# A change to a kernel

A Trainium2 kernel in raw Bass. Each change is traced through the code before it is run; then its result is given, and at the end why.

## The reference

~~~python
import numpy as np
import jax
import jax.numpy as jnp
def _softmax(x, axis=-1):
    return jax.nn.softmax(x, axis=axis)
def _gelu(x):
    return jax.nn.gelu(x, approximate=True)
def _silu(x):
    return jax.nn.silu(x)
def _sigmoid(x):
    return jax.nn.sigmoid(x)
def _layernorm(x, axis=-1, eps=1e-05):
    m = jnp.mean(x, axis=axis, keepdims=True)
    v = jnp.var(x, axis=axis, keepdims=True)
    return (x - m) / jnp.sqrt(v + eps)
def _scatter_add(tgt, idx, src, axis=0):
    return tgt.at[idx].add(src)
def _segment_sum(src, seg, n):
    return jax.ops.segment_sum(src, seg, n)
kernel_name = 'mk_adj_resnorm_d1_adj_r2_bf0363'
def setup_inputs(seed: int=0):
    np.random.seed(seed)
    _w = jnp.asarray
    def _rec_inputs():
        import jax
        import jax.numpy as jnp
        _gk = jax.random.key(seed)
        x = -0.000929 + 1 * jax.random.normal(jax.random.fold_in(_gk, 1), (8192, 128), jnp.float32)
        _a = jax.random.bernoulli(jax.random.fold_in(_gk, 2), 0.000244141, (8192, 8192))
        adj = _a.astype(jnp.int32)
        return (x, adj)
    x, adj = _rec_inputs()
    def _L0_gnn_setup():
        import jax, jax.numpy as jnp
        import numpy as np
        N = 4096
        D_IN = 128
        D_OUT = 128
        ALPHA = 0.2
        NEG = -9000000000000000.0
        key = jax.random.key(seed)
        k1, k2, k3, k4 = jax.random.split(key, 4)
        input = jax.random.normal(k1, (N, D_IN), dtype=jnp.float32)
        adj = jax.random.randint(k2, (N, N), 0, 2, dtype=jnp.int32)
        lim_w = 1.414 * np.sqrt(6.0 / (D_IN + D_OUT))
        W = jax.random.uniform(k3, (D_IN, D_OUT), jnp.float32, -lim_w, lim_w)
        lim_a = 1.414 * np.sqrt(6.0 / (2 * D_OUT + 1))
        a = jax.random.uniform(k4, (2 * D_OUT, 1), jnp.float32, -lim_a, lim_a)
        return {'input': input, 'adj': adj, 'W': W, 'a': a}
    _L0_gnn_all = _L0_gnn_setup()
    _L0_gnn_in = {k: v for k, v in _L0_gnn_all.items() if k in ('W', 'a')}
    del _L0_gnn_all
    return {'x': x, 'adj': adj, 'L0_gnn_W': _L0_gnn_in['W'], 'L0_gnn_a': _L0_gnn_in['a']}
def reference(x, adj, L0_gnn_W, L0_gnn_a):
    import jax
    import jax.numpy as jnp
    def _L0_gnn_ref(input, adj, W, a):
        import jax, jax.numpy as jnp
        import numpy as np
        N = 4096
        D_IN = 128
        D_OUT = 128
        ALPHA = 0.2
        NEG = -9000000000000000.0
        h = input @ W
        a1 = a[:D_OUT, 0]
        a2 = a[D_OUT:, 0]
        e = (h @ a1)[:, None] + (h @ a2)[None, :]
        e = jnp.where(e > 0, e, ALPHA * e)
        e = jnp.where(adj > 0, e, NEG)
        attention = jax.nn.softmax(e, axis=1)
        h_prime = attention @ h
        return jax.nn.elu(h_prime)
    x = _layernorm(x + _L0_gnn_ref(x, adj, L0_gnn_W, L0_gnn_a), axis=-1)
    return x
_drawn_inputs = setup_inputs
def setup_inputs(seed=0):
    import zlib
    import numpy as np
    out = dict(_drawn_inputs(seed))
    spreads = {}
    factors = {}
    for name, (base, spread) in spreads.items():
        noise = np.random.default_rng([zlib.crc32(name.encode()), seed]).standard_normal(out[name].shape)
        drawn = base * np.exp(spread * noise) if base else spread * noise
        out[name] = jnp.asarray(drawn.astype(out[name].dtype))
    for name, factor in factors.items():
        out[name] = (out[name] * factor).astype(out[name].dtype)
    return out
~~~

## The kernel

This version passes the check below. Parts that the changes do not touch are left out, as marked.

~~~python
from contextlib import ExitStack
import concourse.bass as bass
from concourse import mybir
SLOTS = 10
CHUNKS = 5
NEG = -9000000000000000.0
ALPHA = 0.2
EPS = 1e-5
class Steps:
    def __init__(self, eng, sem):
        self.eng, self.sem, self.n = eng, sem, 0
    def after(self, instruction):
        self.n += 1
        instruction.then_inc(self.sem, 1)
        self.eng.wait_ge(self.sem, self.n)
def hold(eng, sem, value, spare):
    eng.wait_ge(sem, value)
    eng.sem_inc(spare, 1)
def graph_attention(nc, x, adj, W, a, out):
    fp32, i32, u32, bf16 = mybir.dt.float32, mybir.dt.int32, mybir.dt.uint32, mybir.dt.bfloat16
    ACT, ALU, AX = mybir.ActivationFunctionType, mybir.AluOpType, mybir.AxisListType
    N, D = x.shape
    P = 128
    assert D == P and adj.shape[0] == N and adj.shape[1] == N
    TILES = N // P
    HALF = N // 2
    BITS = 8
    FOLD = HALF // BITS
    assert FOLD == 512
    PAIR = 2
    GROUPS = 2
    BODY = PAIR * GROUPS
    BODIES = TILES // BODY
    HALVES = 2 * BODY
    LOAD_SLOTS = 4
    LOW_ONE = 2.0 ** -133
    UNIT = 2.0 ** -23
    PEELS = 2
    EXP_BITS = 0x7f800000
    FIRST_EXP = 127 + 9
    COL_0 = FOLD * (FIRST_EXP + BITS - 1) + HALF
    NO_CODE = COL_0 - N - FOLD
    EDGES = CHUNKS * P // PAIR
    def pieces(t):
        for c in range(CHUNKS):
            lo, hi = max(c * P, t * EDGES), min((c + 1) * P, (t + 1) * EDGES)
            if lo < hi:
                yield c, lo - c * P, hi - c * P, lo - t * EDGES
    SPANS = [[piece[0] for piece in pieces(t)] for t in range(PAIR)]
    SPAN = len(SPANS[0])
    assert all(len(span) == SPAN for span in SPANS)
    CODES = 16
    SENT = CODES + 2
    ROW_COL, START_COL = CODES, CODES + 1
    adj_tiles = adj.rearrange("(t p) c -> t p c", p=P)
    out_tiles = out.rearrange("(t p) c -> p t c", p=P)
    x_tiles = x.rearrange("(t p) c -> p t c", p=P)
    with ExitStack() as stack:
        sb = lambda name, shape, dt: stack.enter_context(nc.sbuf_tensor(name, shape, dt))
        ps = lambda name, shape, dt: stack.enter_context(nc.psum_tensor(name, shape, dt))
        sem = lambda name: stack.enter_context(nc.semaphore(name))
        x_sb = sb("x_sb", [P, TILES, D], fp32)
        adj_sb = sb("adj_sb", [P, LOAD_SLOTS, HALF], i32)
        adj_low = adj_sb[:].bitcast(bf16).rearrange("p s (c two) -> p s c two", two=2)
# ... lines 65 to 67 left out
        bit_ident = sb("bit_ident", [P, BITS, P], bf16)
# ... lines 69 to 76 left out
        before = sb("before", [P, P], fp32)
# ... lines 78 to 92 left out
        minus_half = sb("minus_half", [P, PAIR], fp32)
# ... lines 94 to 140 left out
        empty_diag = sb("empty_diag", [P, GROUPS, PAIR, P], fp32)
        z_one = sb("z_one", [P, PAIR, D], fp32)
        z_exp = sb("z_exp", [P, GROUPS, PAIR, D], fp32)
        elu = sb("elu", [P, PAIR, D], fp32)
        stats = sb("stats", [P, PAIR, 6], fp32)
        mean_var = sb("mean_var", [P, GROUPS, PAIR, 2], fp32)
        var_eps = sb("var_eps", [P, PAIR], fp32)
        guess_i = sb("guess_i", [P, PAIR], i32)
        rstd = sb("rstd", [P, GROUPS, PAIR], fp32)
        scaled_mean = sb("scaled_mean", [P, PAIR], fp32)
        shift = sb("shift", [P, GROUPS, PAIR], fp32)
        late_var = sb("late_var", [P, GROUPS, PAIR], fp32)
        newton = sb("newton", [P, PAIR], fp32)
        newton2 = sb("newton2", [P, PAIR], fp32)
        n_bad_f = sb("n_bad_f", [P, 1], fp32)
        n_bad = sb("n_bad", [1, 1], i32)
        key = sb("key", [P, TILES], fp32)
        key_max = sb("key_max", [P, 1], fp32)
        this_key = sb("this_key", [1, 1], fp32)
        this_row = sb("this_row", [1, 1], i32)
        key_bc = sb("key_bc", [P, 1], fp32)
        adj_row = sb("adj_row", [TILES, P], i32)
        x_row = sb("x_row", [1, D], fp32)
        t_all = sb("t_all", [P, TILES], fp32)
        x_dot = sb("x_dot", [1, D], fp32)
# ... lines 166 to 185 left out
        r_out = sb("r_out", [1, D], fp32)
        fold = ps("fold", [P, LOAD_SLOTS, FOLD], fp32)
        small = ps("small", [P, 512], fp32)
        x_att_ps = ps("x_att_ps", [P, PAIR, 256], fp32)
        h_ps = ps("h_ps", [P, PAIR, 256], fp32)
        misc = ps("misc", [P, 512], fp32)
        starts_ps = misc[:, 160:160 + PAIR]
        edge_in_ps = small[:, 64:64 + CHUNKS * SENT].rearrange("p (c k) -> p c k", k=SENT)
        t_row_ps = misc[:, 192:192 + PAIR * SLOTS].rearrange("p (t k) -> p t k", k=SLOTS)
        share_ps = small[:, 256:256 + CHUNKS * SLOTS].rearrange("p (c k) -> p c k", k=SLOTS)
        x_loaded = [sem(f"x_loaded{q}") for q in range(4)]
        weights_loaded = sem("weights_loaded")
        loaded = [sem(f"loaded{s}") for s in range(LOAD_SLOTS)]
        gathered = [sem(f"gathered{g}") for g in range(GROUPS)]
        out_stored = sem("out_stored")
        x_again = sem("x_again")
        iotas_ready = sem("iotas_ready")
        v_const = sem("v_const")
        consts_ready = sem("consts_ready")
        w_turned = sem("w_turned")
        wt_ready = sem("wt_ready")
        wa_made = sem("wa_made")
        x_summed = sem("x_summed")
        x_mean_ready = sem("x_mean_ready")
        nb_cleared = sem("nb_cleared")
        squared = sem("squared")
        folded = sem("folded")
        picked = sem("picked")
        listed = sem("listed")
        v_step = sem("v_step")
# ... lines 216 to 257 left out
        sp_spare, pool_spare, act_spare, pe_spare, dve_spare = [
            sem(f"{e}_spare") for e in ("sp", "pool", "act", "pe", "dve")]
        def stage(i, g, k):
            j, place = i - (k - g + 1) // GROUPS, (g - k) % GROUPS
            return None if isinstance(j, int) and not 0 <= j < BODIES else (j, place)
        def steps(eng, step):
            for n in range(3 * GROUPS):
                step(n // GROUPS, n % GROUPS)
            with eng.Fori(3, BODIES - 1) as i:
                for g in range(GROUPS):
                    step(i, g)
        STORES = [(0, 12), (12, 24), (24, GROUPS * BODIES - 5)] + [(GROUPS * BODIES - k, GROUPS * BODIES - k + 1)
                                                                   for k in (5, 4, 3)]
        x_back = adj_sb[:, 2:4, :].bitcast(fp32).rearrange("p s (t c) -> p (s t) c", c=D)
        final = (BODIES - 1, GROUPS - 1)
        back1, back2, back3, back4, back5 = (stage(*final, k) for k in range(1, 6))
        is_final = lambda j, g: isinstance(j, int) and (j, g) == final
        is_late = lambda j, g: isinstance(j, int) and (j, g) in (back1, final)
        in_pair = lambda bank: bank.rearrange("p (t c) -> p t c", c=256)
        h_of = lambda j, g: in_pair(fold[:, g, :]) if is_late(j, g) else h_ps
        x_att_of = lambda j, g: in_pair(fold[:, 2, :]) if is_final(j, g) else x_att_ps
        tiles_of = lambda j, g: bass.ds(j * BODY + g * PAIR, PAIR)
        nb_of = lambda j, g: nb[:, GROUPS if is_final(j, g) else g, :, :]
        first = lambda j: isinstance(j, int) and j == 0
        count = lambda j, g: j * GROUPS + (g + 1)
        landings = lambda i, h: i * (16 * HALVES // LOAD_SLOTS) + 16 * (h // LOAD_SLOTS + 1)
        def edges_to_rows(eng, j, g):
            hold(eng, edge_in_ready, count(j, g), pool_spare if eng is nc.gpsimd else dve_spare)
            for t in range(PAIR):
                for k, c in enumerate(SPANS[t]):
                    last_one = eng.tensor_scalar(edge_row[:, g, t, k, :], row_iota[:, t * P:(t + 1) * P],
                                                 edge_in[:, c, ROW_COL:ROW_COL + 1], None, ALU.is_equal)
            last_one.then_inc(edge_row_made, 1)
        def spread_weights(eng, j, g):
            spare = pool_spare if eng is nc.gpsimd else dve_spare
            hold(eng, edge_w_ready, count(j, g), spare)
            if not (first(j) and g == 0):
                hold(eng, summed, count(j, g) - 1, spare)
            for t in range(PAIR):
                for k, c in enumerate(SPANS[t]):
                    if eng is nc.vector:
                        last_one = eng.tensor_scalar(spread[:, t, k, :], edge_row[:, g, t, k, :], edge_w[:, c:c + 1],
                                                     None, ALU.mult)
                if eng is nc.gpsimd:
                    mine = edge_w[:, SPANS[t][0]:SPANS[t][0] + SPAN]
                    last_one = eng.tensor_tensor(spread[:, t, :, :], edge_row[:, g, t, :, :],
                                                 mine.unsqueeze(2).to_broadcast([P, SPAN, P]), ALU.mult)
            last_one.then_inc(spread_ready, 1)
        with nc.Block() as block:
            @block.sync
            def _(sp):
                Q = TILES // 4
                def step(i, g):
                    for h in range(g * 2 * PAIR, (g + 1) * 2 * PAIR):
                        if not (first(i) and h < LOAD_SLOTS):
                            sp.wait_ge(squared, i * HALVES + (h + 1 - LOAD_SLOTS))
                            sp.wait_ge(folded, i * HALVES + (h + 1 - LOAD_SLOTS))
                        tile = adj_tiles[bass.ds(i * BODY + h // 2, 1), :, (h % 2) * HALF:(h % 2 + 1) * HALF]
                        nc.sync.dma_start(adj_sb[:, h % LOAD_SLOTS, :], tile.rearrange("o p c -> (o p) c")
                                          ).then_inc(loaded[h % LOAD_SLOTS], 16)
                    if first(i) and g == 0:
                        for q in range(4):
                            nc.sync.dma_start(x_sb[:, q * Q:(q + 1) * Q, :],
                                              x_tiles[:, q * Q:(q + 1) * Q, :]).then_inc(x_loaded[q], 16)
                steps(sp, step)
                step(*back1)
                step(*final)
                for lo, hi in STORES:
                    sp.wait_ge(scaled, hi)
                    nc.sync.dma_start(out_tiles[:, lo * PAIR:hi * PAIR, :], x_sb[:, lo * PAIR:hi * PAIR, :]
                                      ).then_inc(out_stored, 16)
                for k, (j, g) in enumerate((back1, final)):
                    sp.wait_ge(late_scaled, k + 1)
                    nc.sync.dma_start(out_tiles[:, tiles_of(j, g), :], x_sb[:, tiles_of(j, g), :]
                                      ).then_inc(out_stored, 16)
                sp.wait_ge(out_stored, 16 * (len(STORES) + 2))
                sp.wait_ge(n_bad_ready, 1)
                n = sp.value_load(n_bad[0:1, 0:1], min_val=0, max_val=N)
                with sp.If(n > 0):
                    nc.sync.dma_start(x_back, x_tiles).then_inc(x_again, 16)
                    sp.wait_ge(x_again, 16)
                    with sp.Fori(0, n) as r:
                        hold(sp, row_picked, r + 1, sp_spare)
                        row = sp.value_load(this_row[0:1, 0:1], min_val=0, max_val=N - 1)
                        nc.sync.dma_start(adj_row[:], adj[bass.ds(row, 1), :].rearrange(
                            "o (c q) -> (o c) q", q=P)).then_inc(row_loaded, 16)
                        nc.sync.dma_start(x_row[:], x[bass.ds(row, 1), :]).then_inc(row_loaded, 16)
                        hold(sp, row_done, r + 1, sp_spare)
                        nc.sync.dma_start(out[bass.ds(row, 1), :], r_out[:]).then_inc(row_stored, 16)
                        hold(sp, row_stored, (r + 1) * 16, sp_spare)
            @block.gpsimd
            def _(pool):
                nc.gpsimd.iota(offset[:], pattern=[[1, P]], base=0, channel_multiplier=-1).then_inc(iotas_ready, 1)
                nc.gpsimd.iota(half_base[:].rearrange("p (t h) s -> p t h s", h=2),
                               pattern=[[0, PAIR], [-HALF, 2], [0, 8]], base=HALF,
                               channel_multiplier=0).then_inc(iotas_ready, 1)
                nc.gpsimd.iota(col_int[:], pattern=[[1, FOLD]], base=-FOLD // 2, channel_multiplier=0
                               ).then_inc(iotas_ready, 1)
                nc.gpsimd.iota(row_id[:], pattern=[[P, TILES]], base=1, channel_multiplier=1).then_inc(iotas_ready, 1)
                nc.gpsimd.iota(edge_iota[:], pattern=[[EDGES, PAIR], [1, EDGES]], base=0, channel_multiplier=0
                               ).then_inc(iotas_ready, 1)
                nc.gpsimd.iota(edge_less_slot[:], pattern=[[P, CHUNKS], [-1, SLOTS]], base=0, channel_multiplier=1
                               ).then_inc(iotas_ready, 1)
                nc.gpsimd.iota(row_iota[:], pattern=[[1, PAIR * P]], base=1, channel_multiplier=0).then_inc(iotas_ready, 1)
                nc.gpsimd.memset(nb[:], 0.0).then_inc(nb_cleared, 1)
                pool.wait_ge(consts_ready, 1)
                pool.wait_ge(nb_cleared, 1)
                def norm_factors(j, g):
                    hold(pool, stats_ready, count(j, g), pool_spare)
                    if not first(j):
                        hold(pool, scaled, count(j, g) - GROUPS, pool_spare)
                    pool.sem_clear(p_step)
                    v = Steps(pool, p_step)
                    v.after(nc.gpsimd.tensor_tensor(var_eps[:], mean_var[:, g, :, 1], eps_all[:], ALU.add))
                    v.after(nc.gpsimd.tensor_tensor(rstd[:, g, :], var_eps[:], minus_half[:], ALU.pow))
                    v.after(nc.gpsimd.tensor_tensor(scaled_mean[:], mean_var[:, g, :, 0], rstd[:, g, :], ALU.mult))
                    nc.gpsimd.tensor_tensor(shift[:, g, :], scaled_mean[:], minus_one[:], ALU.mult
                                            ).then_inc(norm_ready, 1)
                def late_factors(j, g):
                    hold(pool, late_ready, g + 1, pool_spare)
                    nc.gpsimd.tensor_tensor(rstd[:, g, :], late_var[:, g, :], minus_half[:], ALU.pow
                                            ).then_inc(late_norm, 1)
                def mark_empty(j, g):
                    hold(pool, listed, count(j, g), pool_spare)
                    if not first(j):
                        hold(pool, summed, count(j, g) - GROUPS, pool_spare)
                    for t in range(PAIR):
                        last = nc.gpsimd.tensor_scalar(empty_diag[:, g, t, :], ident[:], found[:, t:t + 1], None,
                                                       ALU.is_gt)
                    last.then_inc(diag_made, 1)
                def tally(j, g):
                    tiles = bass.ds(j * BODY + g * PAIR, PAIR)
                    halves = bass.ds(j * HALVES + g * 2 * PAIR, 2 * PAIR)
                    hold(pool, squared, j * HALVES + (g + 1) * 2 * PAIR, pool_spare)
                    nc.gpsimd.tensor_copy(half_sum_all[:, halves], half_sum[:, g * 2 * PAIR:(g + 1) * 2 * PAIR]
                                          ).then_inc(sums_kept, 1)
                    hold(pool, routed, count(j, g), pool_spare)
                    nc.gpsimd.tensor_copy(counts_all[:, :, tiles], counts[:]).then_inc(tallied, 1)
                def gather(j, g):
                    hold(pool, indexed, count(j, g), pool_spare)
                    if not first(j) and not is_final(j, g):
                        hold(pool, summed, count(j, g) - GROUPS, pool_spare)
                    for c in range(CHUNKS):
                        nc.gpsimd.indirect_dma_start(
                            out=nb_of(j, g)[:, c, :], out_offset=None, in_=x[:, :],
                            in_offset=bass.IndirectOffsetOnAxis(ap=index[:, g, c:c + 1], axis=0),
                            bounds_check=N - 1, oob_is_err=False).then_inc(gathered[g], 16)
                def step(i, g):
                    p1, p2, p4 = (stage(i, g, k) for k in (1, 2, 4))
                    if p4:
                        norm_factors(*p4)
                    if p1:
                        mark_empty(*p1)
                        tally(*p1)
                        gather(*p1)
                    if p2:
                        spread_weights(nc.gpsimd, *p2)
                    if p1:
                        edges_to_rows(nc.gpsimd, *p1)
                steps(pool, step)
                step(*back1)
                norm_factors(*back4)
                mark_empty(*back1)
                tally(*back1)
                gather(*back1)
                edges_to_rows(nc.gpsimd, *back1)
                spread_weights(nc.gpsimd, *back2)
                tally(*final)
                gather(*final)
                mark_empty(*final)
                norm_factors(*back3)
                norm_factors(*back2)
                late_factors(*back1)
                late_factors(*final)
            @block.scalar
            def _(act):
                nc.scalar.dma_start(W_sb[:], W).then_inc(weights_loaded, 16)
                with nc.allow_non_contiguous_dma(reason="256 numbers, one per partition"):
                    nc.scalar.dma_start(a_sb[:, 0:1], a[D:2 * D, :]).then_inc(weights_loaded, 16)
                    nc.scalar.dma_start(a_sb[:, 1:2], a[0:D, :]).then_inc(weights_loaded, 16)
                act.wait_ge(w_turned, 1)
                nc.scalar.copy(WT_sb[:], misc[:, 0:P]).then_inc(wt_ready, 1)
                def square_half(i, g, q):
                    h = g * 2 * PAIR + q
                    act.wait_ge(loaded[h % LOAD_SLOTS], landings(i, h))
                    if not (first(i) and h < 2):
                        act.wait_ge(squared, i * HALVES + (h - 1))
                    if q == 0 and not first(i):
                        act.wait_ge(sums_kept, count(i, g) - GROUPS)
                    nc.scalar.activation(adj_squared[:, h % 2, :], adj_sb[:, h % LOAD_SLOTS, :], ACT.Square,
                                         accum_out=half_sum[:, h:h + 1]).then_inc(squared, 1)
                def exp_weights(j, g):
                    act.wait_ge(scored, count(j, g))
                    nc.scalar.activation(weight[:], score_e[:], ACT.Exp).then_inc(weighed, 1)
                def exp_elu(j, g):
                    act.wait_ge(h_made, count(j, g))
                    if not first(j):
                        act.wait_ge(h_read, count(j, g) - GROUPS)
                    nc.scalar.activation(z_exp[:, g, :, :], h_of(j, g)[:, :, 0:D], ACT.Exp).then_inc(elu_exp, 1)
                def copy_sums(j, g):
                    act.wait_ge(summed, count(j, g))
                    if not (first(j) and g == 0):
                        act.wait_ge(h_made, count(j, g) - 1)
                    nc.scalar.copy(x_att[:], x_att_of(j, g)[:, :, 0:P]).then_inc(x_att_ready, 1)
                def scale(j, g):
                    act.wait_ge(norm_ready, count(j, g))
                    for t in range(PAIR):
                        tile = j * BODY + g * PAIR + t
                        last = nc.scalar.activation(x_sb[:, bass.ds(tile, 1), :], x_sb[:, bass.ds(tile, 1), :], ACT.Identity,
                                                    bias=shift[:, g, t:t + 1], scale=rstd[:, g, t:t + 1])
                    last.then_inc(scaled, 1)
                def step(i, g):
                    now, p2, p3, p5 = (stage(i, g, k) for k in (0, 2, 3, 5))
                    if p5:
                        scale(*p5)
                    square_half(*now, 0)
                    square_half(*now, 1)
                    square_half(*now, 2)
                    if p3:
                        copy_sums(*p3)
                    if p2:
                        exp_weights(*p2)
                    square_half(*now, 3)
                    if p3:
                        exp_elu(*p3)
                steps(act, step)
                step(*back1)
                step(*final)
                scale(*back4)
                exp_weights(*back1)
                copy_sums(*back2)
                exp_elu(*back2)
                copy_sums(*back1)
                exp_elu(*back1)
                scale(*back3)
                exp_weights(*final)
                scale(*back2)
                copy_sums(*final)
                exp_elu(*final)
                act.wait_ge(n_bad_ready, 1)
                n = act.value_load(n_bad[0:1, 0:1], min_val=0, max_val=N)
                with act.If(n > 0):
                    with act.Fori(0, n) as r:
                        hold(act, row_to_act, r * 2 + 1, act_spare)
                        nc.scalar.activation(r_w[:], r_e[:], ACT.Exp, bias=r_negmax_bc[:, 0:1],
                                             accum_out=r_wsum[:]).then_inc(act_to_row, 1)
                        hold(act, row_to_act, r * 2 + 2, act_spare)
                        nc.scalar.activation(r_zexp[:], r_zneg[:], ACT.Exp).then_inc(act_to_row, 1)
            @block.tensor
            def _(pe):
                pe.wait_ge(weights_loaded, 48)
                pe.wait_ge(consts_ready, 1)
                nc.tensor.transpose(misc[:, 0:P], W_sb[:], ident[:]).then_inc(w_turned, 1)
                pe.wait_ge(wt_ready, 1)
                for k in range(2):
                    last = nc.tensor.matmul(misc[:, P + k * D:P + (k + 1) * D], a_bc[:, k, :], WT_sb[:],
                                            start=True, stop=True)
                last.then_inc(wa_made, 1)
                sums = h_ps[:].rearrange("p t c -> p (t c)")
                ROWS = 512 // D
                def sum_rows(lo, hi):
                    for t in range(lo, hi, ROWS):
                        if t % (TILES // 4) == 0:
                            pe.wait_ge(x_loaded[t // (TILES // 4)], 16)
                        last = nc.tensor.matmul(sums, ones[:], x_sb[:, t:t + ROWS, :].rearrange("p t c -> p (t c)"),
                                                start=t == 0, stop=t + ROWS == TILES)
                    if hi == TILES:
                        last.then_inc(x_summed, 1)
                def fold_half(i, g, q):
                    h = g * 2 * PAIR + q
                    pe.wait_ge(loaded[h % LOAD_SLOTS], landings(i, h))
                    if not (first(i) and h < LOAD_SLOTS):
                        pe.wait_ge(picked, i * HALVES + (h + 1 - LOAD_SLOTS))
                    nc.tensor.matmul(fold[:, h % LOAD_SLOTS, :], ident_bf[:], col_no[:], start=True, stop=False)
                    for b in range(BITS):
                        last = nc.tensor.matmul(fold[:, h % LOAD_SLOTS, :], bit_ident[:, b, :],
                                                adj_low[:, h % LOAD_SLOTS, b * FOLD:(b + 1) * FOLD, 0],
                                                start=False, stop=b == BITS - 1)
                    last.then_inc(folded, 1)
                def count_starts(j, g):
                    pe.wait_ge(listed, count(j, g))
                    nc.tensor.matmul(starts_ps, before[:], found, start=True, stop=True).then_inc(starts_made, 1)
                def fill_edges(j, g):
                    pe.wait_ge(routed, count(j, g))
                    for t in range(PAIR):
                        for c, lo, hi, e in pieces(t):
                            last = nc.tensor.matmul(edge_in_ps[lo:hi, c, :], row_edge[:, g, t, e:e + hi - lo],
                                                    sent[:, t, :], start=True, stop=True)
                    last.then_inc(edges_filled, 1)
                def send_scores(j, g):
                    pe.wait_ge(edge_row_made, count(j, g))
                    pe.wait_ge(t_ready, count(j, g))
                    for t in range(PAIR):
                        for k, c in enumerate(SPANS[t]):
                            last = nc.tensor.matmul(t_row_ps[:, t, :], edge_row[:, g, t, k, :], t_slot[:, c, :],
                                                    start=k == 0, stop=k == SPAN - 1)
                    last.then_inc(t_sent, 1)
                def send_shares(j, g):
                    pe.wait_ge(shared, count(j, g))
                    for t in range(PAIR):
                        for c, lo, hi, e in pieces(t):
                            last = nc.tensor.matmul(share_ps[lo:hi, c, :], row_edge[:, g, t, e:e + hi - lo],
                                                    share[:, t, :], start=True, stop=True)
                    last.then_inc(share_sent, 1)
                def sum_neighbours(j, g):
                    pe.wait_ge(spread_ready, count(j, g))
                    pe.wait_ge(diag_made, count(j, g))
                    if first(j) and g == 0:
                        pe.wait_ge(x_mean_ready, 1)
                    elif not is_final(j, g):
                        pe.wait_ge(x_att_ready, count(j, g) - 1)
                    for t in range(PAIR):
                        for k, c in enumerate(SPANS[t]):
                            nc.tensor.matmul(x_att_of(j, g)[:, t, 0:P], nb_of(j, g)[:, c, :], spread[:, t, k, :],
                                             start=k == 0, stop=False)
                        last = nc.tensor.matmul(x_att_of(j, g)[:, t, 0:P], x_mean_bc[:], empty_diag[:, g, t, :],
                                                start=False, stop=True)
                    last.then_inc(summed, 1)
                def times_W(j, g):
                    pe.wait_ge(x_att_ready, count(j, g))
                    if not (first(j) and g == 0) and not is_late(j, g):
                        pe.wait_ge(h_read, count(j, g) - 1)
                    for t in range(PAIR):
                        last = nc.tensor.matmul(h_of(j, g)[:, t, 0:D], x_att[:, t, :], W_sb[:], start=True, stop=True)
                    last.then_inc(h_made, 1)
                def step(i, g):
                    now, p1, p2, p3 = (stage(i, g, k) for k in range(4))
                    fold_half(*now, 0)
                    if p1:
                        count_starts(*p1)
                    fold_half(*now, 1)
                    if p3:
                        sum_neighbours(*p3)
                    if p1:
                        fill_edges(*p1)
                    if p2:
                        send_scores(*p2)
                    fold_half(*now, 2)
                    fold_half(*now, 3)
                    if p3:
                        times_W(*p3)
                    if p2:
                        send_shares(*p2)
                    if first(i):
                        sum_rows(g * TILES // GROUPS, (g + 1) * TILES // GROUPS)
                def keep_warm(products):
                    for _ in range(products):
                        nc.tensor.matmul(fold[:, 3, :], bit_ident[:, 0, :], adj_low[:, 0, 0:FOLD, 0],
                                         start=True, stop=True)
                steps(pe, step)
                step(*back1)
                step(*final)
                count_starts(*final)
                keep_warm(8)
                fill_edges(*final)
                send_scores(*back1)
                sum_neighbours(*back2)
                send_shares(*back1)
                times_W(*back2)
                sum_neighbours(*back1)
                times_W(*back1)
                keep_warm(8)
                send_scores(*final)
                keep_warm(8)
                send_shares(*final)
                pe.wait_ge(bad_counted, 1)
                nc.tensor.matmul(misc[0:1, 0:1], n_bad_f[:], ones[:, 0:1], start=True, stop=True
                                 ).then_inc(bad_summed, 1)
                keep_warm(4)
                sum_neighbours(*final)
                times_W(*final)
                pe.wait_ge(n_bad_ready, 1)
                n = pe.value_load(n_bad[0:1, 0:1], min_val=0, max_val=N)
                with pe.If(n > 0):
                    pe.wait_ge(x_again, 16)
                    with pe.Fori(0, n) as r:
                        hold(pe, row_to_pe, r * 6 + 1, pe_spare)
                        nc.tensor.transpose(misc[0:1, 0:P], key_max[:], ident[:]).then_inc(pe_to_row, 1)
                        hold(pe, row_picked, r + 1, pe_spare)
                        nc.tensor.matmul(misc[:, P:P + 1], ones[0:1, :], this_key[:], start=True, stop=True
                                         ).then_inc(pe_to_row, 1)
                        hold(pe, row_to_pe, r * 6 + 2, pe_spare)
                        nc.tensor.matmul(misc[:, P + 1:P + 2], ones[0:1, :], r_s[:], start=True, stop=True
                                         ).then_inc(pe_to_row, 1)
                        hold(pe, row_to_pe, r * 6 + 3, pe_spare)
                        nc.tensor.transpose(misc[:, 2 * P:2 * P + TILES], mask[:], ident[0:TILES, 0:TILES]
                                            ).then_inc(pe_to_row, 1)
                        hold(pe, row_to_pe, r * 6 + 4, pe_spare)
                        nc.tensor.transpose(misc[0:1, 0:P], r_max[:], ident[:]).then_inc(pe_to_row, 1)
                        hold(pe, row_to_pe, r * 6 + 5, pe_spare)
                        nc.tensor.matmul(misc[:, P:P + 1], ones[0:1, :], r_negmax[:], start=True, stop=True
# ... lines 649 to 660 left out
            def _(dve):
# ... lines 662 to 688 left out
                def own_scores(q):
                    dve.wait_ge(x_loaded[q], 16)
                    v.after(nc.vector.tensor_tensor(x_times_wa[:], x_sb[:, q * quarter:(q + 1) * quarter, :],
                                                    wa_bc[:, 1:2, :].to_broadcast([P, quarter, D]), ALU.mult))
                    v.after(nc.vector.reduce_sum(s_all[:, q * quarter:(q + 1) * quarter], x_times_wa[:], AX.X))
                def mean_row():
                    dve.wait_ge(x_summed, 1)
                    v.after(nc.vector.reduce_sum(x_sum[:], h_ps[:].rearrange("p t c -> p (t c)").rearrange(
                        "p (k d) -> p d k", d=D), AX.X))
                    nc.vector.tensor_scalar(x_mean_bc[:], x_sum[:], 1.0 / N, None, ALU.mult).then_inc(x_mean_ready, 1)
                v = None
                def pick(i, g, q):
                    h = g * 2 * PAIR + q
                    hold(dve, folded, i * HALVES + (h + 1), dve_spare)
                    nc.vector.max(top_map[:, q, :], fold[:, h % LOAD_SLOTS, :]).then_inc(picked, 1)
                def lists(j, g):
                    flat = [P, 2 * PAIR * 8]
                    dve.wait_ge(picked, j * HALVES + (g + 1) * 2 * PAIR)
                    v.after(nc.vector.tensor_scalar(top_int[:], top_map[:].rearrange("p q s -> p (q s)"),
                                                    1.0 / UNIT, float(FOLD // 2), ALU.mult, ALU.add))
# ... lines 709 to 768 left out
                def neighbour_scores(j, g):
                    dve.wait_ge(gathered[g], (j + 1) * (16 * CHUNKS))
                    for c in range(CHUNKS):
                        last = nc.vector.tensor_tensor_reduce(
                            out=dot[:, c, :], in0=nb_of(j, g)[:, c, :], in1=wa_bc[:, 0, :], scale=1.0, scalar=0.0,
                            op0=ALU.mult, op1=ALU.add, accum_out=t_edge[:, c:c + 1])
                    v.after(last)
                    nc.vector.tensor_tensor(t_slot[:], at_slot[:, g, :, :],
                                            t_edge[:].unsqueeze(2).to_broadcast([P, CHUNKS, SLOTS]),
                                            ALU.mult).then_inc(t_ready, 1)
                def scores(j, g):
# ... lines 780 to 788 left out
                    nc.vector.tensor_tensor(score_e[:], score_l[:],
                                            row_max[:].unsqueeze(2).to_broadcast(slots),
                                            ALU.subtract).then_inc(scored, 1)
                def weights(j, g):
                    dve.wait_ge(weighed, count(j, g))
                    v.after(nc.vector.reduce_sum(w_sum[:], weight[:], AX.X))
                    v.after(nc.vector.reciprocal(w_inv[:], w_sum[:]))
                    nc.vector.tensor_tensor(share[:], weight[:],
                                            w_inv[:].unsqueeze(2).to_broadcast([P, PAIR, SLOTS]),
                                            ALU.mult).then_inc(shared, 1)
                def edge_weights(j, g):
                    dve.wait_ge(share_sent, count(j, g))
                    if not (first(j) and g == 0):
                        dve.wait_ge(spread_ready, count(j, g) - 1)
                    v.after(nc.vector.tensor_tensor(own_share[:], share_ps, at_slot[:, g, :, :], ALU.mult))
                    nc.vector.reduce_sum(edge_w[:], own_share[:], AX.X).then_inc(edge_w_ready, 1)
                def finish(j, g):
# ... lines 806 to 815 left out
                    for t in range(PAIR):
                        tile = j * BODY + g * PAIR + t
                        last = nc.vector.bn_stats(stats[:, t, :], x_sb[:, bass.ds(tile, 1), :])
                    v.after(last)
                    for t in range(PAIR):
                        last = nc.vector.bn_aggr(mean_var[:, g, t, :], stats[:, t, :])
                    if not is_late(j, g):
                        last.then_inc(stats_ready, 1)
                        return
                    v.after(last)
                    nc.vector.tensor_scalar(late_var[:, g, :], mean_var[:, g, :, 1], EPS, None, ALU.add
                                            ).then_inc(late_ready, 1)
                def scale_late(j, g):
                    dve.wait_ge(late_norm, g + 1)
                    for t in range(PAIR):
                        tile = j * BODY + g * PAIR + t
                        last = nc.vector.tensor_scalar(x_sb[:, tile, :], x_sb[:, tile, :], mean_var[:, g, t, 0:1],
                                                       rstd[:, g, t:t + 1], ALU.subtract, ALU.mult)
                    last.then_inc(late_scaled, 1)
                def count_bad():
                    halves = half_sum_all[:].rearrange("p (t h) -> p t h", h=2)
                    tiles = "p (j t) -> p j t"
                    dve.wait_ge(sums_kept, BODIES * GROUPS)
                    dve.wait_ge(tallied, BODIES * GROUPS)
                    v.after(nc.vector.reduce_sum(expected[:], halves, AX.X))
                    for t in range(PAIR):
                        last = nc.vector.tensor_scalar(over[:].rearrange(tiles, t=PAIR)[:, :, t],
                                                       ends_all.rearrange(tiles, t=PAIR)[:, :, t],
                                                       float((t + 1) * EDGES), None, ALU.is_gt)
                    v.after(last)
                    v.after(nc.vector.tensor_tensor(short[:], found_all, expected[:], ALU.not_equal))
                    v.after(nc.vector.tensor_tensor(bad[:], short[:], over[:], ALU.max))
                    v.after(nc.vector.tensor_tensor(key[:], bad[:], row_id[:], ALU.mult))
                    nc.vector.reduce_sum(n_bad_f[:], bad[:], AX.X).then_inc(bad_counted, 1)
                def keep_count():
                    dve.wait_ge(bad_summed, 1)
                    nc.vector.tensor_copy(n_bad[:], misc[0:1, 0:1]).then_inc(n_bad_ready, 1)
                def fresh_steps():
                    nonlocal v
                    dve.sem_clear(v_step)
                    v = Steps(dve, v_step)
                def step(i, g):
                    now, p1, p2, p3, p4 = (stage(i, g, k) for k in range(5))
                    fresh_steps()
                    if p4:
                        finish(*p4)
                    if p1:
                        route(*p1)
                    if p2:
                        neighbour_scores(*p2)
                    pick(*now, 0)
                    if p1:
                        indices(*p1)
                    pick(*now, 1)
                    if p2:
                        scores(*p2)
                        weights(*p2)
                    pick(*now, 2)
                    pick(*now, 3)
                    lists(*now)
                    if p2:
                        edge_weights(*p2)
                    if first(i):
                        own_scores(2 * g)
                        own_scores(2 * g + 1)
                    if isinstance(i, int) and (i, g) == (1, 0):
                        mean_row()
                def norm(v, y, parts, var, var_e, guess, inv, t1, t2):
                    for part, st, mv in parts:
                        last = nc.vector.bn_stats(st, part)
# ... lines 886 to 908 left out
                spread_weights(nc.vector, *back1)
                dve.wait_ge(spread_ready, count(*back2))
                edges_to_rows(nc.vector, *final)
                fresh_steps()
# ... lines 913 to 927 left out
                with dve.If(n > 0):
# ... lines 929 to 934 left out
                    with dve.Fori(0, n) as r:
# ... lines 936 to 976 left out
                        nc.vector.tensor_scalar(r_out[:], r_y[:], mean_var[0:1, 0, 0, 0:1], rstd[0:1, 0, 0:1],
                                                ALU.subtract, ALU.mult).then_inc(row_done, 1)
                        hold(dve, row_stored, (r + 1) * 16, dve_spare)
_INS = ['x', 'adj', 'L0_gnn_W', 'L0_gnn_a']
_OUTS = [((8192, 128), 'float32')]
def kernel(**inputs):
# ... lines 983 to 988 left out
    for name in _INS:
        a = _np.ascontiguousarray(inputs[name])
        arrays[f"in_{name}"] = a
        args.append(nc.dram_tensor(f"in_{name}", a.shape, _mybir.dt.from_np(a.dtype), kind="ExternalInput").ap())
    for i, (shape, dtype) in enumerate(_OUTS):
        dt = _mybir.dt.from_np(_np.dtype(dtype))
        args.append(nc.dram_tensor(f"out_{i}", shape, dt, kind="ExternalOutput").ap())
# ... lines 996 to 999 left out
~~~

## The check

Each version is built for the chip and then run in the instruction-level simulator with its race detector on. The run must end, and the outputs must be finite and agree with the reference within bounds. A version can fail by a data race, a semaphore race, a deadlock, NaN or inf, wrong values, a read of memory that it has not written, or a refusal by the build. The simulator fills memory that was never written with NaN and refuses most reads of bytes that still belong to an earlier tile.

## Change 1, to the kernel above

~~~diff
--- before.py
+++ after.py
@@ -150,6 +150,7 @@
         scaled_mean = sb("scaled_mean", [P, PAIR], fp32)
         shift = sb("shift", [P, GROUPS, PAIR], fp32)
         late_var = sb("late_var", [P, GROUPS, PAIR], fp32)
+        late_rstd = sb("late_rstd", [P, GROUPS, PAIR], fp32)
         newton = sb("newton", [P, PAIR], fp32)
         newton2 = sb("newton2", [P, PAIR], fp32)
         n_bad_f = sb("n_bad_f", [P, 1], fp32)
@@ -196,6 +197,7 @@
         x_loaded = [sem(f"x_loaded{q}") for q in range(4)]
         weights_loaded = sem("weights_loaded")
         loaded = [sem(f"loaded{s}") for s in range(LOAD_SLOTS)]
+        rest_loaded = sem("rest_loaded")
         gathered = [sem(f"gathered{g}") for g in range(GROUPS)]
         out_stored = sem("out_stored")
         x_again = sem("x_again")
@@ -281,6 +283,7 @@
         first = lambda j: isinstance(j, int) and j == 0
         count = lambda j, g: j * GROUPS + (g + 1)
         landings = lambda i, h: i * (16 * HALVES // LOAD_SLOTS) + 16 * (h // LOAD_SLOTS + 1)
+        is_last_half = lambda i, h: isinstance(i, int) and (i, h) == (BODIES - 1, HALVES - 1)
         def edges_to_rows(eng, j, g):
             hold(eng, edge_in_ready, count(j, g), pool_spare if eng is nc.gpsimd else dve_spare)
             for t in range(PAIR):
@@ -312,9 +315,14 @@
                         if not (first(i) and h < LOAD_SLOTS):
                             sp.wait_ge(squared, i * HALVES + (h + 1 - LOAD_SLOTS))
                             sp.wait_ge(folded, i * HALVES + (h + 1 - LOAD_SLOTS))
-                        tile = adj_tiles[bass.ds(i * BODY + h // 2, 1), :, (h % 2) * HALF:(h % 2 + 1) * HALF]
-                        nc.sync.dma_start(adj_sb[:, h % LOAD_SLOTS, :], tile.rearrange("o p c -> (o p) c")
-                                          ).then_inc(loaded[h % LOAD_SLOTS], 16)
+                        parts = 2 if is_final(i, g) and h == HALVES - 1 else 1
+                        size = HALF // parts
+                        for k in range(parts):
+                            lo = (h % 2) * HALF + k * size
+                            tile = adj_tiles[bass.ds(i * BODY + h // 2, 1), :, lo:lo + size]
+                            nc.sync.dma_start(adj_sb[:, h % LOAD_SLOTS, k * size:(k + 1) * size],
+                                              tile.rearrange("o p c -> (o p) c")).then_inc(
+                                                  rest_loaded if k else loaded[h % LOAD_SLOTS], 16)
                     if first(i) and g == 0:
                         for q in range(4):
                             nc.sync.dma_start(x_sb[:, q * Q:(q + 1) * Q, :],
@@ -375,7 +383,7 @@
                                             ).then_inc(norm_ready, 1)
                 def late_factors(j, g):
                     hold(pool, late_ready, g + 1, pool_spare)
-                    nc.gpsimd.tensor_tensor(rstd[:, g, :], late_var[:, g, :], minus_half[:], ALU.pow
+                    nc.gpsimd.tensor_tensor(late_rstd[:, g, :], late_var[:, g, :], minus_half[:], ALU.pow
                                             ).then_inc(late_norm, 1)
                 def mark_empty(j, g):
                     hold(pool, listed, count(j, g), pool_spare)
@@ -419,10 +427,10 @@
                 norm_factors(*back4)
                 mark_empty(*back1)
                 tally(*back1)
+                edges_to_rows(nc.gpsimd, *back1)
                 gather(*back1)
-                edges_to_rows(nc.gpsimd, *back1)
+                tally(*final)
                 spread_weights(nc.gpsimd, *back2)
-                tally(*final)
                 gather(*final)
                 mark_empty(*final)
                 norm_factors(*back3)
@@ -440,6 +448,8 @@
                 def square_half(i, g, q):
                     h = g * 2 * PAIR + q
                     act.wait_ge(loaded[h % LOAD_SLOTS], landings(i, h))
+                    if is_last_half(i, h):
+                        act.wait_ge(rest_loaded, 16)
                     if not (first(i) and h < 2):
                         act.wait_ge(squared, i * HALVES + (h - 1))
                     if q == 0 and not first(i):
@@ -488,12 +498,12 @@
                 copy_sums(*back2)
                 exp_elu(*back2)
                 copy_sums(*back1)
-                exp_elu(*back1)
                 scale(*back3)
                 exp_weights(*final)
-                scale(*back2)
+                exp_elu(*back1)
                 copy_sums(*final)
                 exp_elu(*final)
+                scale(*back2)
                 act.wait_ge(n_bad_ready, 1)
                 n = act.value_load(n_bad[0:1, 0:1], min_val=0, max_val=N)
                 with act.If(n > 0):
@@ -530,6 +540,8 @@
                         pe.wait_ge(picked, i * HALVES + (h + 1 - LOAD_SLOTS))
                     nc.tensor.matmul(fold[:, h % LOAD_SLOTS, :], ident_bf[:], col_no[:], start=True, stop=False)
                     for b in range(BITS):
+                        if is_last_half(i, h) and b == BITS // 2:
+                            pe.wait_ge(rest_loaded, 16)
                         last = nc.tensor.matmul(fold[:, h % LOAD_SLOTS, :], bit_ident[:, b, :],
                                                 adj_low[:, h % LOAD_SLOTS, b * FOLD:(b + 1) * FOLD, 0],
                                                 start=False, stop=b == BITS - 1)
@@ -600,25 +612,26 @@
                         send_shares(*p2)
                     if first(i):
                         sum_rows(g * TILES // GROUPS, (g + 1) * TILES // GROUPS)
-                def keep_warm(products):
+                def keep_warm(products, bank=3):
                     for _ in range(products):
-                        nc.tensor.matmul(fold[:, 3, :], bit_ident[:, 0, :], adj_low[:, 0, 0:FOLD, 0],
+                        nc.tensor.matmul(fold[:, bank, :], bit_ident[:, 0, :], adj_low[:, 0, 0:FOLD, 0],
                                          start=True, stop=True)
                 steps(pe, step)
                 step(*back1)
                 step(*final)
+                pe.wait_ge(picked, BODIES * HALVES - 3)
+                keep_warm(11, 0)
                 count_starts(*final)
-                keep_warm(8)
+                keep_warm(5)
                 fill_edges(*final)
                 send_scores(*back1)
                 sum_neighbours(*back2)
                 send_shares(*back1)
                 times_W(*back2)
                 sum_neighbours(*back1)
+                send_scores(*final)
                 times_W(*back1)
-                keep_warm(8)
-                send_scores(*final)
-                keep_warm(8)
+                keep_warm(4)
                 send_shares(*final)
                 pe.wait_ge(bad_counted, 1)
                 nc.tensor.matmul(misc[0:1, 0:1], n_bad_f[:], ones[:, 0:1], start=True, stop=True
@@ -830,7 +843,7 @@
                     for t in range(PAIR):
                         tile = j * BODY + g * PAIR + t
                         last = nc.vector.tensor_scalar(x_sb[:, tile, :], x_sb[:, tile, :], mean_var[:, g, t, 0:1],
-                                                       rstd[:, g, t:t + 1], ALU.subtract, ALU.mult)
+                                                       late_rstd[:, g, t:t + 1], ALU.subtract, ALU.mult)
                     last.then_inc(late_scaled, 1)
                 def count_bad():
                     halves = half_sum_all[:].rearrange("p (t h) -> p t h", h=2)
~~~

### Trace

1. The hunks, in order.
   - New SBUF `late_rstd` [128,2,2] fp32.
   - New semaphore `rest_loaded`.
   - New predicate `is_last_half`.
   - SP: the last half-tile load is split into two DMAs.
   - Pool: `late_factors` writes `late_rstd` instead of `rstd`.
   - Pool tail: `edges_to_rows(back1)` moves before `gather(back1)`, and `tally(final)` before `spread_weights(back2)`.
   - ACT: `square_half` waits `rest_loaded`.
   - ACT tail: `exp_elu(back1)` moves after `exp_weights(final)`, and `scale(back2)` goes last.
   - PE: `fold_half` waits `rest_loaded` at b=4.
   - PE tail: `keep_warm` gains a bank; there is a new `picked` wait with `keep_warm(11, 0)`; `send_scores(final)` moves before `times_W(back1)`; the warm counts change.
   - DVE: `scale_late` reads `late_rstd`.

2. Constants. TILES=64, HALF=4096, BODIES=16, HALVES=8. final=(15,1), back1=(15,0), back2=(14,1), back3=(14,0), back4=(13,1). Their counts are 32, 31, 30, 29, 28. `late_rstd` costs 16 bytes per partition, so no space question arises.

3. The split load. In the `Fori` trips i is not an int, so `is_final` is false and parts=1, as before. In step(0,0), h=0..3 give one DMA each with lo=0 or 4096. In step(15,1) with h=7, parts=2, size=2048, lo=4096 then 6144, into columns 0:2048 and 2048:4096 of slot 3. The first part increments `loaded[3]`, the second `rest_loaded`. `landings(15,7)` = 15*32+32 = 512, and slot 3 gets 32 halves times 16 = 512. The Trainium skill says only the full 16 of a DMA means all its data landed, and that DMAs in flight should not share a semaphore; each part has its own here.

4. Readers of the split half. ACT waits both `loaded[3]` and `rest_loaded`. PE products b=0..3 read columns 0:2048; `pe.wait_ge(rest_loaded, 16)` stands before b=4, whose columns start at 2048. Both parts are issued after `squared` and `folded` reach 124, which frees slot 3. `keep_warm` reads slot 0 only, and no later load writes slot 0.

5. Does `keep_warm(11, 0)` overwrite a fold that is still being read? Fold bank 0 last held h=4 of body 15, and its pick raises `picked` to 125. The wait is `BODIES * HALVES - 3` = 125, and DVE alone raises `picked`, in order. Picks of h=5..7 read banks 1 to 3, which are separate 2 KiB banks. PE can reach this wait because it has already issued the last folds. `h_of(back1)` also lies in bank 0, written later by PE with `start=True`. `keep_warm(5)` on bank 3 still follows `listed` 32 from `count_starts(final)`. The last `keep_warm(4)` uses bank 3, which holds neither h nor x_att. The bank use is ordered.

6. Pool, `edges_to_rows(back1)` before `gather(back1)`. It writes `edge_row[:, 0]`, last used by back3. Pool's earlier `spread_weights(back3)` held `edge_w_ready` 29, which follows `share_sent` 29, which PE issues after `send_scores(back3)`; so PE has read those rows. Pool's own reader, `spread_weights(back3)`, raises `spread_ready` 29, which PE waits for in `sum_neighbours(back3)` before `fill_edges(back1)`, so Pool's hold on `edge_in_ready` 31 covers that read. Its wait, `edge_in_ready` 31, needs PE's `fill_edges(back1)` in step(final), which does not need `gather(back1)`. The rest of `indices` is left out; nothing printed ties it to that gather.

7. Pool, `tally(final)` before `spread_weights(back2)`. Could it wait on something that needs `spread_ready` 30? It holds `squared` 128 and `routed` 32. For `squared`, ACT passes `copy_sums(back3)` (`summed` 29) and `exp_weights(back2)` (`scored` 30), neither needing `spread_ready` 30. For `routed`, DVE's `edge_weights(back1)` does wait `spread_ready` 30, so `route(final)` must come before it. The place of that call is left out, but PE fixes it: `fill_edges(final)` waits `routed` 32 and precedes `send_shares(back1)`, whose `share_sent` 31 `edge_weights(back1)` needs. In the passing version `route(final)` therefore already precedes it. Anything DVE did earlier through PE also had to be possible before `sum_neighbours(back2)`. No cycle appears.

8. PE, `send_scores(final)` before `times_W(back1)`. It writes `t_row_ps` in `misc`. The old scores must have been read: `send_shares(back1)` waited `shared` 31, which DVE raises after reading them. `starts_ps`, in the same bank, was read before `routed` 32. So there is no collision from this move.

9. The waits of that move are `edge_row_made` 32 and `t_ready` 32. `edges_to_rows(nc.vector, *final)` sits behind `spread_weights(nc.vector, *back1)`, which needs `summed` 30, already issued; `sum_neighbours(back1)` then gets `spread_ready` 31. `gather(final)` on Pool follows only satisfied items. The remaining question: does DVE run `finish(back1)`, which needs `h_made` 31, before `neighbour_scores(final)`? Those DVE tail lines are left out.

10. The same question is sharper on ACT, since `exp_elu(back1)` now follows `exp_weights(final)`, which waits `scored` 32. If `finish(back1)` preceded `scores(final)` on DVE, a cycle would form. The version before gives evidence. There Pool's `late_factors(back1)` wrote `rstd[:, 0, :]` while ACT's `scale(back3)` read those bytes. Printed Pool waits on `scaled` stop at 28, and `scale(back3)` makes 29. The order therefore had to reach Pool through `stats_ready` or `late_ready`, raised by `finish(back1)` or a `finish` before it; the `exp_elu` calls that these wait for stood before `scale(back3)` and could not supply it. What ACT did next was `exp_weights(final)`, so DVE most likely took `weighed` 32 first, placing `scores(final)` before `finish(back1)`. A hidden wait on `scaled` in `finish` could also explain it, so this is support rather than proof.

11. ACT's other moves. `copy_sums(final)` waits `h_made` 31, so `x_att` is free. `exp_elu(back1)` waits `h_made` 31, and `z_exp[:, 0]` is guarded by `h_read` 29. `scale(back2)` last delays `scaled` 30; SP merely stores later, and the printed Pool holds need at most 28. No printed wait before `exp_elu(final)` needs `scaled` 30.

12. `scale(back2)` reads `rstd[:, 1]` and `shift[:, 1]` after `exp_elu(final)`. Would `late_factors(final)` overwrite its `rstd`? It now writes `late_rstd[:, 1]`, and `scale_late` reads `late_rstd` after `late_norm`, so each name is written before its read. Pool tensor_tensor with `pow` on SBUF is the same operation as before, and the DVE scalar keeps its [P,1] shape. The repair loop reads `rstd[0:1, 0, 0:1]`, a different group from the one `scale(back2)` reads.

13. Weighing. The load split, bank 0 reuse, Pool moves and renamed buffer close on printed lines. The riskiest access is the delayed `scale(back2)` read of `rstd[:, 1]`, closed by `late_factors` writing `late_rstd`. The open risk is a deadlock in the hidden DVE tail, which step 10 makes unlikely. The forecast is a pass.

Verdict before the run: it passes the check (chance of passing: 84 in 100).

### Result

The version passed the check. It also gave the right result on a Trainium2 chip.

## Why change 1 passed

A near version failed with a data race:

~~~text
PsumBankConflict: PSUM bank conflict (core 0): DVE READ(fold) and the earlier PE WRITE(fold) both use PSUM bank 3, partitions 0-31, and nothing orders them: the earlier instruction is PE instruction #2042 and engine DVE is only synchronized with PE instructions through #2030.
Prior Instruction I-2072 :  PE Matmult out=[dt.float32@fold_set+1536:[[2048, 128], [1, 512]]] in=[dt.bfloat16@adj_sb_set:[[32768, 128], [2, 512]], dt.bfloat16@bit_ident_set:[[1024, 128], [1, 128]]] start_tensor_calc=True stop_tensor_calc=True tile_size=(128, 128) tile_position=(0, 0) 
[cut]
~~~

From that version to this one:

~~~diff
--- before.py
+++ after.py
@@ -151,4 +151,5 @@
         shift = sb("shift", [P, GROUPS, PAIR], fp32)
         late_var = sb("late_var", [P, GROUPS, PAIR], fp32)
+        late_rstd = sb("late_rstd", [P, GROUPS, PAIR], fp32)
         newton = sb("newton", [P, PAIR], fp32)
         newton2 = sb("newton2", [P, PAIR], fp32)
@@ -383,5 +384,5 @@
                 def late_factors(j, g):
                     hold(pool, late_ready, g + 1, pool_spare)
-                    nc.gpsimd.tensor_tensor(rstd[:, g, :], late_var[:, g, :], minus_half[:], ALU.pow
+                    nc.gpsimd.tensor_tensor(late_rstd[:, g, :], late_var[:, g, :], minus_half[:], ALU.pow
                                             ).then_inc(late_norm, 1)
                 def mark_empty(j, g):
@@ -612,12 +613,13 @@
                     if first(i):
                         sum_rows(g * TILES // GROUPS, (g + 1) * TILES // GROUPS)
-                def keep_warm(products):
+                def keep_warm(products, bank=3):
                     for _ in range(products):
-                        nc.tensor.matmul(fold[:, 3, :], bit_ident[:, 0, :], adj_low[:, 0, 0:FOLD, 0],
+                        nc.tensor.matmul(fold[:, bank, :], bit_ident[:, 0, :], adj_low[:, 0, 0:FOLD, 0],
                                          start=True, stop=True)
                 steps(pe, step)
                 step(*back1)
                 step(*final)
-                keep_warm(11)
+                pe.wait_ge(picked, BODIES * HALVES - 3)
+                keep_warm(11, 0)
                 count_starts(*final)
                 keep_warm(5)
@@ -842,5 +844,5 @@
                         tile = j * BODY + g * PAIR + t
                         last = nc.vector.tensor_scalar(x_sb[:, tile, :], x_sb[:, tile, :], mean_var[:, g, t, 0:1],
-                                                       rstd[:, g, t:t + 1], ALU.subtract, ALU.mult)
+                                                       late_rstd[:, g, t:t + 1], ALU.subtract, ALU.mult)
                     last.then_inc(late_scaled, 1)
                 def count_bad():
~~~

The easiest place to break is the warm-up block that PE issues right after `step(*final)`, while DVE may still be picking the last folds. `fold_half` fills bank `h % LOAD_SLOTS`, so bank 3 holds h=7, the very last half, and its reader is `nc.vector.max(top_map[:, q, :], fold[:, h % LOAD_SLOTS, :])`.

The near version ran `keep_warm(11)` there into `fold[:, 3, :]` with no wait on `picked`. Its message names a DVE read and a PE write of fold in PSUM bank 3, with DVE synchronized with PE only through #2030 while the write is #2042; the printed matmul reads `bit_ident` with start and stop both set, as `keep_warm` does. It also reads `adj_sb` from offset 0, which is slot 0, while a fold into bank 3 reads slot 3, so it is a `keep_warm` product. The only printed DVE read of that bank is `pick`, and the pick of h=3 is already ordered by the `picked` wait of `fold_half`, so the read is the h=7 pick.

This version writes bank 0, last filled by h=4, whose pick brings `picked` to 15*8+5 = 125. `pe.wait_ge(picked, BODIES * HALVES - 3)` waits for exactly 128-3 = 125. The picks of h=5, 6 and 7 read banks 1, 2 and 3, so the products may overlap them. `keep_warm(5)` returns to bank 3 only after `count_starts(*final)` has waited `listed` 32; the printed start of `lists` waits `picked` 128. The rule is in the message and in the Trainium skill's page on PSUM: engines must be kept apart by bank.

The trace in hindsight. The forecast was right. Step 5 decided it: bank 0, value 125 and the separate banks recount correctly, as do 512 in step 3 and 124 in step 4. Steps 6, 7, 9 and 10 rested partly on left-out lines (`indices`, the `route` call, the DVE tail); step 10 called its own argument support rather than proof. The pass settles that the reordered tail does not deadlock under the checker. It also shows that DVE runs `scores(final)` before `finish(back1)`, since by step 10 the other order would form a cycle. Step 12 treated the rename as the guard for the delayed `scale(back2)`; the near version lacked the rename too, but its printed message concerns only fold, so no run shown here tells whether `rstd` raced there.

To carry over. When filler matmuls are added to keep PE busy, check which PSUM bank they write, who last reads that bank, and that a wait which covers that read precedes the first filler.
